# A change to a kernel

A Trainium2 kernel in raw Bass. Each change is traced through the code before it is run; then its result is given, and at the end why.

## The inputs

The reference program's inputs, by name, type and shape:

~~~text
L0_attn_x: float32 [1, 2048, 256]
L0_attn_W_qkv: float32 [256, 768]
L0_attn_W_o: float32 [256, 256]
L0_ffn_w_gate_up: float32 [2048, 256]
L0_ffn_w_proj: float32 [256, 1024]
L1_attn_Wq: float32 [256, 256]
L1_attn_bq: float32 [256]
L1_attn_Wk: float32 [256, 256]
L1_attn_bk: float32 [256]
L1_attn_Wv: float32 [256, 256]
L1_attn_bv: float32 [256]
L1_attn_Wo: float32 [256, 256]
L1_attn_bo: float32 [256]
L1_ffn_w_gate: float32 [256, 1024]
L1_ffn_w_up: float32 [256, 1024]
L1_ffn_w_down: float32 [1024, 256]
~~~

## The kernel

This version passes the check below. Parts that the changes do not touch are left out, as marked.

~~~python
from collections import namedtuple
from contextlib import ExitStack
import numpy as np
import concourse.bass as bass
from concourse import mybir
F32 = mybir.dt.float32
F32R = mybir.dt.float32r
BF16 = mybir.dt.bfloat16
ALU = mybir.AluOpType
ACT = mybir.ActivationFunctionType
AX = mybir.AxisListType
P = 128
TOK = 2048
D = 256
NT = TOK // P
BLK = 512
NB = TOK // BLK
TPB = BLK // P
KD = D // P
HEADS = 16
HD = D // HEADS
HID = 4 * D
NCH = HID // P
# ... lines 24 to 40 left out
def named(g, nc, prefix, names):
    sems = [nc.alloc_semaphore(name=f"{prefix}_{n}") for n in names.split()]
# ... lines 43 to 46 left out
def recycle(nc, g):
    nc.all_engine_barrier()
    nc.clear_and_free_semaphores(g.sems)
    nc.all_engine_barrier()
    g.sems = []
# ... lines 52 to 58 left out
def is_last(b):
    return isinstance(b, int) and b == NB - 1
# ... lines 61 to 72 left out
def dve_normalise(e, g, s, n, b):
# ... lines 74 to 76 left out
    for j in range(TPB):
        ins = e.tensor_scalar(g.xn[:, j, :], g.x[:, ds(b * TPB + j, 1), :].rearrange("p a d -> p (a d)"),
                              g.mv[:, j, 0:1], g.rstd[:, j:j + 1], ALU.subtract, ALU.mult)
# ... lines 80 to 83 left out
def pe_transpose(e, g, s, n, bank):
    e.wait_ge(s.xn, n)
    for k in range(KD):
# ... lines 87 to 89 left out
def act_hi(e, g, s, n, bank, xh=None):
    e.wait_ge(s.tr, n)
    for k in range(KD):
        e.activation((xh or g.xh)[:, k, :], g.ps[:, bank + k, :], ACT.Copy).then_inc(s.xhi, 1)
def dve_lo(e, g, s, n, bank, xh=None, xl=None):
    for k in range(KD):
        e.wait_ge(s.xhi, (n - 1) * KD + k + 1)
        e.tensor_tensor((xl or g.xl)[:, k, :], g.ps[:, bank + k, :], (xh or g.xh)[:, k, :].bitcast(F32),
                        ALU.subtract).then_inc(s.xlo, 1)
def setup_phase(nc, g, a):
    NW = KD * 2 * HID + NCH * D
    C = 512
    with ExitStack() as ctx:
        s = named(g, nc, "set", "cst xin x0 w0 w1 w2 wb ab sums sc big neg mag wh df done misc")
        raw = ctx.enter_context(nc.sbuf_tensor("set_raw", [P, NW], F32))
# ... lines 105 to 115 left out
        def _(e):
            e.dma_start(g.cst[:, :], a["consts"]).then_inc(s.cst, 16)
            xv = a["x"].rearrange("(t p) d -> p t d", p=P)
            for k, sem in enumerate([s.w0, s.w1]):
                e.dma_start(raw[:, k * 2 * HID:(k + 1) * 2 * HID], a["w_gu"][k * P:(k + 1) * P, :]).then_inc(sem, 16)
                if k == 0:
                    e.dma_start(g.x[:, 0:TPB, :], xv[:, 0:TPB, :]).then_inc(s.x0, 16)
            e.dma_start(raw[:, KD * 2 * HID:].rearrange("p (c d) -> p c d", c=NCH),
# ... lines 124 to 130 left out
        def _(e):
# ... lines 132 to 134 left out
            for c in range(n):
                cs = slice(c * C, (c + 1) * C)
                e.wait_ge(s.wh, c + 1)
                e.tensor_tensor(what[:, c % SL, :], what[:, c % SL, :], wb[:, cs], ALU.subtract).then_inc(s.df, 1)
                e.wait_ge(s.df, c + 1)
                e.tensor_tensor(g.wt[:, cs], wb[:, cs], what[:, c % SL, :], ALU.add).then_inc(s.done, 1)
# ... lines 141 to 144 left out
        def _(e):
            for c in range(n):
                part = 2 * HID // C
                if c % part == 0:
                    e.wait_ge([s.w0, s.w1, s.w2][c // part], 16)
                e.activation(wb[:, c * C:(c + 1) * C], raw[:, c * C:(c + 1) * C], ACT.Copy).then_inc(s.wb, 1)
# ... lines 151 to 154 left out
        def _(e):
# ... lines 156 to 165 left out
        def _(e):
            e.wait_ge(s.cst, 16)
            e.tensor_copy(g.identb[:, :], g.ident[:, :])
            e.tensor_copy(ones[:, :], g.cst[:, P + BLK:2 * P + BLK]).then_inc(s.cst, 1)
# ... lines 170 to 174 left out
                if c >= SL:
                    e.wait_ge(s.done, c - SL + 1)
                e.tensor_scalar(what[:, h, :], wb[:, cs], 0.0, 2.0, ALU.is_gt, ALU.mult).then_inc(s.neg, 1)
                e.wait_ge(s.sc, c + 1)
                e.scalar_tensor_tensor(out=mag[:, h, :], in0=sc[:, cs], scalar=257.0 / 512.0, in1=ab[:, cs],
                                       op0=ALU.mult, op1=ALU.is_lt).then_inc(s.big, 1)
                e.wait_ge(s.big, c + 1)
                e.tensor_tensor(mag[:, h, :], mag[:, h, :], sc[:, cs], ALU.mult).then_inc(s.mag, 1)
                e.wait_ge(s.mag, c + 1)
                e.wait_ge(s.neg, c + 1)
                e.scalar_tensor_tensor(out=what[:, h, :], in0=what[:, h, :], scalar=-1.0, in1=mag[:, h, :],
                                       op0=ALU.add, op1=ALU.mult).then_inc(s.wh, 1)
                if c == 3:
                    e.wait_ge(s.x0, 16)
                    dve_stats(e, g, ln, 1, 0)
                if c == 6:
                    dve_normalise(e, g, ln, 1, 0)
                if c == n - 2:
                    dve_lo(e, g, ln, 1, 4)
# ... lines 194 to 204 stand in the diff
        return 0 if is_last(b) else b + 1
    with ExitStack() as ctx:
        s = named(g, nc, name, names)
        def sb(n, shape, dt):
            return ctx.enter_context(nc.sbuf_tensor(f"{name}_{n}", shape, dt))
        h32 = sb("h", [P, 2, GCH, BLK], F32)
        hh, hl = sb("hh", [P, 2, GCH, BLK], F32R), sb("hl", [P, 2, GCH, BLK], F32R)
        sil = sb("silu", [P, 2, BLK], F32)
        if ternary:
            sq = sb("sq", [P, 2, BLK], F32)
            ssq = sb("ssq", [P, 2, BLK], F32)
            ms, inv = sb("ms", [P, TPB], F32), sb("inv", [P, TPB], F32)
            w_up = [g.wt[:, 0:KD * 2 * HID].rearrange("p (k h) -> p k h", k=KD)]
            w_dn = [g.wt[:, KD * 2 * HID:].rearrange("p (c d) -> p c d", c=NCH)]
            terms = [(0, 0), (0, 1)]
            hs = h32
        else:
            ab = sb("abs", [P, 2, GCH, BLK], F32)
            win = sb("win", [P, 6, BLK], BF16)
            rank = sb("rank", [P, GCH, BLK], BF16)
            w_up = [t[:, :].rearrange("p (k h) -> p k h", k=KD) for t in (g.wgu_h, g.wgu_l)]
            w_dn = [t[:, :].rearrange("p (c d) -> p c d", c=NCH) for t in (g.wdn_h, g.wdn_l)]
            terms = [(0, 0), (0, 1), (1, 0)]
            hs = ab
# ... lines 229 to 234 stand in the diff
            return [t[:, ds(b * NCH * WP - NCH * WP + c * WP, WP)] for t in split[0]]
        block = ctx.enter_context(nc.Block())
        @block.tensor
        def _(e):
            def gate_up(b, c):
                n = b * NCH + c
                if not (is_first(b) and c < 3) and c != 1:
                    e.wait_ge(s.mul, n - 1 if c in (0, NCH - 1) else n - 2)
                if ternary and c == 4 and not is_first(b):
                    e.wait_ge(s.ms, b)
                for half in range(2):
                    col = half * HID + c * P
                    for k in range(KD):
                        if c == 0 and half == 0 and not is_first(b):
                            e.wait_ge(s.xlo, b * KD - KD + k + 1)
                        for q, (w, x) in enumerate(terms):
                            ins = e.matmul(g.ps[:, slots[c] + half, :], w_up[w][:, k, col:col + P], xp[x][:, k, :],
                                           start=k == 0 and q == 0, stop=k == KD - 1 and q == len(terms) - 1)
                ins.then_inc(s.gu, 1)
            def down(b, u, tiles=range(TPB)):
# ... lines 255 to 257 left out
                for j in tiles:
                    todo = [(i, w, x) for i in range(GCH) for w, x in terms]
                    for q, (i, w, x) in enumerate(todo):
                        ins = e.matmul(g.ps[:, 6 + j // 2, (j % 2) * D:(j % 2 + 1) * D], hp[x][:, u, i, j * P:(j + 1) * P],
# ... lines 262 to 273 left out
            def body(b):
                for c in range(NCH):
                    gate_up(b, c)
                    if ternary:
# ... lines 278 to 282 left out
                    elif not is_first(b):
                        if c == 4:
                            down(b - 1, 0)
                        if c == NCH - 2 and not is_last(b):
                            down(b - 1, 1, range(TPB // 2))
                        if c == NCH - 1:
                            down(b - 1, 1, range(0 if is_last(b) else TPB // 2, TPB))
# ... lines 290 to 293 left out
            if ternary:
                e.wait_ge(s.xlo, NB * KD)
# ... lines 296 to 300 left out
        def _(e):
# ... lines 302 to 307 left out
            def hi(b, c):
                if not ternary:
# ... lines 310 to 312 left out
                e.activation(hh[:, c // GCH, c % GCH, :], hs[:, c // GCH, c % GCH, :], ACT.Copy).then_inc(s.hhi, 1)
            def side(b, c):
                n = b * NCH + c
                e.wait_ge(s.mul, n + 1)
                if ternary:
                    hi(b, c)
                    if not (is_first(b) and c < 2):
                        e.wait_ge(s.sqc, n - 1)
                    e.activation(sq[:, c % 2, :], h32[:, c // GCH, c % GCH, :], ACT.Square).then_inc(s.sq, 1)
                else:
                    if not is_first(b):
                        e.wait_ge(s.hlo, n - NCH + 1)
                    e.activation(ab[:, c // GCH, c % GCH, :], h32[:, c // GCH, c % GCH, :], ACT.Abs).then_inc(s.abs, 1)
            def body(b):
                for c in range(NCH):
                    if c == NCH - 1 and feeds(b):
                        e.wait_ge(s.gu, b * NCH + NCH)
                        act_hi(e, g, s, b + 1, TB)
                    silu(b, c)
                    if c:
# ... lines 333 to 338 stand in the diff
                        if c == 0 and is_last(b):
                            e.wait_ge(s.wdown, 16)
                        raw, hi_part, _ = weight_piece(b, c)
                        e.activation(hi_part, raw, ACT.Copy).then_inc(s.whi, 1)
                    if not ternary and c == 0 and not is_first(b):
                        for i in range(GCH):
                            hi(b - 1, i)
                    if not ternary and c == GCH and not is_first(b):
                        for i in range(GCH):
                            hi(b - 1, GCH + i)
            blocks_of(e, body)
            side(NB - 1, NCH - 1)
            if not ternary:
                for i in range(NCH):
                    hi(NB - 1, i)
        @block.vector
        def _(e):
            def multiply(b, c):
                n = b * NCH + c
                e.wait_ge(s.silu, n + 1)
                if not is_first(b):
                    e.wait_ge(s.sq if ternary else s.keep, n - NCH + 1)
                e.tensor_tensor(h32[:, c // GCH, c % GCH, :], sil[:, c % 2, :], g.ps[:, slots[c] + 1, :],
                                ALU.mult).then_inc(s.mul, 1)
            def lo(b, c):
                e.wait_ge(s.hhi, b * NCH + c + 1)
                e.tensor_tensor(hl[:, c // GCH, c % GCH, :], h32[:, c // GCH, c % GCH, :],
                                hh[:, c // GCH, c % GCH, :].bitcast(F32), ALU.subtract).then_inc(s.hlo, 1)
            PAIRS = [(0, 1), (0, 2), (0, 3), (1, 2), (1, 3), (2, 3)]
            def choose(b, u, i):
# ... lines 369 to 375 left out
                elif i == 2:
# ... lines 377 to 379 left out
                    e.tensor_tensor(rank[:, 2, :], win[:, 5, :], win[:, 1, :], ALU.subtract)
                    e.tensor_tensor(rank[:, 3, :], win[:, 2, :], win[:, 4, :], ALU.add).then_inc(s.sum, 1)
                else:
                    e.wait_ge(s.sum, un + 1)
                    e.tensor_tensor(rank[:, 0, :], rank[:, 0, :], win[:, 2, :], ALU.add)
                    e.tensor_tensor(rank[:, 1, :], rank[:, 1, :], win[:, 0, :], ALU.subtract)
                    e.tensor_tensor(rank[:, 2, :], rank[:, 2, :], win[:, 3, :], ALU.subtract)
                    e.tensor_tensor(rank[:, 3, :], rank[:, 3, :], win[:, 5, :], ALU.add).then_inc(s.rank, 1)
                    e.wait_ge(s.rank, un + 1)
                    for m, (bound, op) in enumerate([(1.5, ALU.is_gt), (0.5, ALU.is_gt), (-0.5, ALU.is_gt), (1.5, ALU.is_lt)]):
                        e.scalar_tensor_tensor(out=ab[:, u, m, :], in0=rank[:, m, :], scalar=bound, in1=h32[:, u, m, :],
                                               op0=op, op1=ALU.mult).then_inc(s.keep, 1)
            def mean_squares(b):
                e.wait_ge(s.sqs, b + 1)
                e.tensor_scalar(ms[:, :], g.ps[:, TB, 0:TPB], 4.0 / HID, 4.0 * RMS_EPS, ALU.mult, ALU.add).then_inc(s.ms, 1)
            def residual(b):
                if ternary:
                    e.wait_ge(s.inv, b + 1)
                e.wait_ge(s.dn, b + 1)
                for j in range(TPB):
                    xt = g.x[:, ds(b * TPB + j, 1), :].rearrange("p a d -> p (a d)")
                    ins = e.scalar_tensor_tensor(out=xt, in0=g.ps[:, 6 + j // 2, (j % 2) * D:(j % 2 + 1) * D],
                                                 scalar=inv[:, j:j + 1] if ternary else 0.5, in1=xt, op0=ALU.mult, op1=ALU.add)
                ins.then_inc(s.res, 1)
            def body(b):
                for c in range(NCH):
# ... lines 406 to 408 left out
                    if ternary:
# ... lines 410 to 421 left out
                    if feeds(b) and c == 1:
                        if is_last(b):
                            e.wait_ge(s.res, 1)
                        dve_stats(e, g, s, b + 1, following(b))
                    if feeds(b) and c == (3 if ternary else 5):
                        dve_normalise(e, g, s, b + 1, following(b))
                if not ternary and not is_first(b) and not is_last(b):
                    residual(b - 1)
            blocks_of(e, body)
            if ternary:
# ... lines 432 to 441 left out
        def _(e):
            def lo(b, c):
                e.wait_ge(s.hhi, b * NCH + c + 1)
                e.tensor_tensor(hl[:, c // GCH, c % GCH, :], hs[:, c // GCH, c % GCH, :],
                                hh[:, c // GCH, c % GCH, :].bitcast(F32), ALU.subtract).then_inc(s.hlo, 1)
# ... lines 447 to 457 left out
            def split_low(b, pieces):
                for c in pieces:
                    raw, hi_part, lo_part = weight_piece(b, c)
                    e.wait_ge(s.whi, (b - 1) * NCH + c + 1)
                    e.tensor_tensor(lo_part, raw, hi_part.bitcast(F32), ALU.subtract).then_inc(s.wlo, 1)
            def inverse(b):
                e.wait_ge(s.ms, b + 1)
                e.tensor_tensor(inv[:, :], ms[:, :], g.mhalf[:, :], ALU.pow).then_inc(s.inv, 1)
            def body(b):
                if not ternary and not is_first(b):
                    for c in range(GCH):
                        lo(b - 1, c)
                if feeds(b):
                    pool_rstd(e, g, s, b + 1)
                if ternary:
                    sum_squares(b, 0)
                    if split and not is_first(b):
                        split_low(b, range(GCH))
                    if not is_first(b):
                        inverse(b - 1)
                    sum_squares(b, 1)
                    if split and not is_first(b):
                        split_low(b, range(GCH, NCH))
# ... lines 481 to 486 stand in the diff
            else:
                for i in range(NCH):
                    lo(NB - 1, i)
        if out is not None:
            @block.sync
            def _(e):
                for b in range(NB):
                    e.wait_ge(s.res, b + 1)
                    e.dma_start(out.rearrange("(t p) d -> p t d", p=P)[:, b * TPB:(b + 1) * TPB, :],
                                g.x[:, b * TPB:(b + 1) * TPB, :]).then_inc(s.out, 16)
                e.wait_ge(s.out, 16 * NB)
        else:
            @block.sync
            def _(e):
                if split:
                    fetch(e, s.wup, ahead[0:1])
                    fetch(e, s.wdown, ahead[1:2])
                else:
                    fetch(e, s.next, ahead)
                    e.wait_ge(s.next, 16 * len(ahead))
Projections = namedtuple("Projections", "tensor scalar vector gpsimd sync load_k queries_stored parts_stored keys_loaded "
                         "pairs_read values_read")
def projections(nc, g, name, rope, a, sb, splits, small):
# ... lines 510 to 521 stand in the diff
    own = sb("parts", [P, NS if rope else NS - 4, 2, BLK], F32R)
    low = slice(HALF // 2, HALF // 2 + 1)
    if rope:
# ... lines 525 to 531 stand in the diff
    kl = [s.kl0, s.kl1, s.kl2, s.kl3]
    tab = [s.tab0, s.tab1] if rope else []
    def section(sec):
        return sec * HD + (sec == 2) * (g.bias_rows + MROWS)
    def slot(b, m):
        return (b * NM + m) % NS
    def parts(b, m):
        q = slot(b, m)
        if rope:
            return own[:, q, :, :]
        return own[:, q, :, :] if q < NS - 4 else spare[:, 2 * (q - NS + 4):2 * (q - NS + 5), :].bitcast(F32R)
    def stored(b, m):
        return 16 * ((b * NM + m) // NS + 1)
    def tensor(e, first_products):
        def body(b):
            for m in range(NM):
                if rope and not (is_first(b) and m < 2):
                    e.wait_ge(s.za, 2 * (b * NM + m - 1))
                if not rope and not is_first(b):
                    e.wait_ge(s.r1, (b - 1) * NM + m + 1)
                for swapped in range(2 if rope else 1):
                    col = swapped * 3 * D + m * P
                    bank = 2 + 2 * (m % 2) + swapped if rope else 2 + m
                    for k in range(KD):
                        if m == 0 and not swapped and not is_first(b):
                            e.wait_ge(s.xlo, b * KD - KD + k + 1)
                        for q, (w, x) in enumerate(terms):
                            ins = e.matmul(g.ps[:, bank, :], wq[w][:, k, col:col + P], xp[x][b % 2][:, k, :],
                                           start=k == 0 and q == 0, stop=k == KD - 1 and q == len(terms) - 1)
                ins.then_inc(s.qk, 1)
                if is_last(b):
                    first_products(m)
                elif m == 2:
                    pe_transpose(e, g, s, b + 1, 0)
            if not is_first(b):
                e.wait_ge(s.vev, 2 * b)
            for j in range(TPB):
                dst = g.ps[:, 6 + j // 2, (j % 2) * D:(j % 2 + 1) * D]
                todo = [(k, w, x) for k in range(KD) for w, x in terms]
                for q, (k, w, x) in enumerate(todo):
                    ins = e.matmul(dst, xp[x][b % 2][:, k, j * P:(j + 1) * P], wq[w][:, k, 2 * D:3 * D],
                                   start=q == 0, stop=not rope and q == len(todo) - 1)
                if rope:
                    ins = e.matmul(dst, g.one_row[:, :], g.brow[:, 0:D], start=False, stop=True)
                if j % 2:
# ... lines 577 to 583 stand in the diff
            body(b)
    def scalar(e):
        def body(b):
            for m in range(NM):
                if rope:
                    e.wait_ge(s.zc, b * NM + m + 1)
                else:
                    e.wait_ge(s.qk, b * NM + m + 1)
                if b * NM + m >= NS:
                    e.wait_ge(cp[slot(b, m)], stored(b, m) - 16)
                e.activation(parts(b, m)[:, 0, :], z[:, m % 2, :] if rope else g.ps[:, 2 + m, :], ACT.Copy).then_inc(s.p0, 1)
                if m == 2 and not is_last(b):
                    act_hi(e, g, s, b + 1, 0, xh[(b + 1) % 2])
            for v in range(2):
                e.wait_ge(s.v, b * 2 + v + 1)
                e.activation(g.v[:, b * TPB + 2 * v:b * TPB + 2 * v + 2, :, 0:HD],
                             g.ps[:, 6 + v, :].rearrange("p (j h d) -> p j h d", j=2, d=HD), ACT.Copy).then_inc(s.vev, 1)
# ... lines 601 to 607 stand in the diff
        def rotate(b, m):
            n = b * NM + m
            slot = 2 + 2 * (m % 2)
            if m == 0:
                e.wait_ge(tab[b % 2], 32 * (b // 2) + 32)
            e.wait_ge(s.qk, n + 1)
            if not (is_first(b) and m < 2):
                e.wait_ge(s.r1, n - 1)
            e.scalar_tensor_tensor(out=z[:, m % 2, :], in0=g.ps[:, slot, :], scalar=g.bqk[:, m:m + 1], in1=cs[:, b % 2, 0, :],
                                   op0=ALU.add, op1=ALU.mult).then_inc(s.za, 1)
            if not (is_first(b) and m < 2):
                e.wait_ge(s.zc, n - 1)
            e.scalar_tensor_tensor(out=zb[:, m % 2, :], in0=g.ps[:, slot + 1, :], scalar=g.bqk[:, NM + m:NM + m + 1],
                                   in1=cs[:, b % 2, 1, :], op0=ALU.add, op1=ALU.mult).then_inc(s.za, 1)
        def remainder(b, m):
            e.wait_ge(s.p0, b * NM + m + 1)
            e.tensor_tensor(parts(b, m)[:, 1, :], z[:, m % 2, :] if rope else g.ps[:, 2 + m, :],
                            parts(b, m)[:, 0, :].bitcast(F32), ALU.subtract).then_inc(s.r1, 1)
        def body(b):
            for m in range(NM):
                if rope:
                    rotate(b, m)
                    if m == NM - 1 and not is_last(b):
                        dve_lo(e, g, s, b + 1, 0, xh[(b + 1) % 2], xl[(b + 1) % 2])
                    if m:
                        remainder(b, m - 1)
                else:
                    remainder(b, m)
                    if m == 2 and not is_last(b):
                        dve_lo(e, g, s, b + 1, 0, xh[(b + 1) % 2], xl[(b + 1) % 2])
                if not is_last(b) and m == 0:
                    dve_normalise(e, g, s, b + 1, b + 1)
                if is_last(b):
                    first_maxima(m)
            if rope:
                remainder(b, NM - 1)
            if b + 2 < NB:
                dve_stats(e, g, s, b + 2, b + 2)
            if is_last(b):
                for j in range(TPB):
                    first_maxima(NM + j)
        for q, (i, c, m) in enumerate(pieces):
            raw, hi, lo = splits[i]
            e.wait_ge(s.whi, q + 1)
            e.tensor_tensor(lo[:, c:c + m], raw[:, c:c + m], hi[:, c:c + m].bitcast(F32), ALU.subtract).then_inc(s.wlo, 1)
        dve_stats(e, g, s, 1, 1)
        if rope:
            one = g.one_col[0:HALF // 2 + 1, :]
            e.tensor_copy(g.one_row[:, :], one.broadcast_to([HALF // 2 + 1, P]))
            e.tensor_scalar(g.brow[:, :], one.broadcast_to([HALF // 2 + 1, 2 * D]), 0.0, None, ALU.mult).then_inc(s.brow, 1)
            e.wait_ge(s.sm, 16 * len(small))
            e.wait_ge(s.brow, 1)
            e.tensor_copy(g.brow[0:1, :], brow_raw[0:1, :]).then_inc(s.brow, 1)
# ... lines 661 to 667 stand in the diff
        e.memset(g.v[:, :, :, HD:HD + 1], 1.0).then_inc(s.vinit, 1)
        def body(b):
            if not is_last(b):
                pool_rstd(e, g, s, b + 1)
            for m in range(NM if rope else 0):
                e.wait_ge(s.za, 2 * (b * NM + m + 1))
                e.tensor_tensor(z[:, m % 2, :], z[:, m % 2, :], zb[:, m % 2, :], ALU.add).then_inc(s.zc, 1)
        for b in range(NB):
            body(b)
    def load_k(e, b):
        for c in range(NM // 2, NM):
            e.wait_ge(cp[slot(b, c)], stored(b, c))
        for sec in range(SECS):
            src = a["qk_scratch"][K_PARTS[sec], 1, :, ds(b * BLK, BLK)].rearrange("(h r d) t -> r d h t", r=2, d=HD)
            for r in range(2):
                row = r * HALF + section(sec)
                e.dma_start(g.kt[row:row + HD, :, ds(b * BLK, BLK)].bitcast(F32), src[r]).then_inc(kl[b], 16)
    def sync(e, first_queries):
        def tables(b):
            for t in range(2):
                e.dma_start(cs[:, b % 2, t, :], a["rope"][t, :, ds(b * BLK, BLK)]).then_inc(tab[b % 2], 16)
# ... lines 689 to 695 stand in the diff
                        a["kx"][8 - g.bias_rows:].rearrange("x (h r) t -> r x h t", r=2)[r]).then_inc(s.vtab, 16)
        for b in range(NB):
            if rope and b < NB - 1:
                if b:
                    e.wait_ge(s.za, 2 * NM * b)
                else:
                    e.wait_ge(s.brow, 4)
                tables(b + 1)
            for m in range(NM):
                e.wait_ge(s.r1, b * NM + m + 1)
                dst = a["qk_scratch"][:, m // 2, m % 2 * P:(m % 2 + 1) * P, b * BLK:(b + 1) * BLK]
                e.dma_start(dst.rearrange("a p t -> p a t"), parts(b, m).bitcast(F32)).then_inc(cp[slot(b, m)], 16)
                if b == 1 and m == 0:
                    load_k(e, 0)
                if b == 1 and m == 1:
                    first_queries(e, 0)
                if b == 2 and m == 0:
                    first_queries(e, 1)
        first_queries(e, 2)
# ... lines 715 to 717 left out
    def parts_stored(e):
        for n in range(NM * NB - NS, NM * NB):
            e.wait_ge(cp[slot(n // NM, n % NM)], stored(n // NM, n % NM))
# ... lines 721 to 724 left out
    def pairs_read(e):
        if rope:
# ... lines 727 to 732 left out
    return Projections(tensor, scalar, vector, gpsimd, sync, load_k, queries_stored, parts_stored, keys_loaded,
                       pairs_read, values_read)
def attention_phase(nc, g, name, rope, a, qx, splits, small):
    names = "ql qnext qrest amm mx cfin cm cp ct ctc cdma st ex pv ose ot ri"
    with ExitStack() as ctx:
        s = named(g, nc, name, names)
        def sb(n, shape, dt, c=ctx):
            return c.enter_context(nc.sbuf_tensor(f"{name}_{n}", shape, dt))
        qt = sb("qt", [P, NPAIR, BLK], F32R)
# ... lines 742 to 746 left out
        ctt = sb("ct", [MROWS * HG, BLK], F32R)
        with ExitStack() as before:
            kv = projections(nc, g, f"{name}_kv", rope, a, lambda n, shape, dt: sb(f"kv_{n}", shape, dt, before), splits, small)
        mrow = XROW + g.bias_rows
        PB = 3
        osb = sb("o", [P, BLK], F32)
        rinv = sb("rinv", [P, TPB, HG], F32)
        pr = sb("probs", [P, PB, HG, BLK], F32)
# ... lines 755 to 760 left out
        for qb, _ in STEPS:
# ... lines 762 to 784 left out
        def max_item(k):
# ... lines 786 to 789 left out
            return st, qb, p, t, c, BLK if c < qb else (t + 1) * P
# ... lines 791 to 795 left out
        def pv_halves(off):
            w = BLK - off
            return [(off, off + w // 2), (off + w // 2, BLK)] if w > 2 * P else [(off, BLK), None]
        def slot_bank(r):
            return SB + 2 * (r % 2)
        def ahead(i):
# ... lines 802 to 804 left out
        def _(e):
# ... lines 806 to 808 left out
            def open_slot():
                if free[ring % 2] is not None:
                    e.wait_ge(*free[ring % 2])
                elif ring:
                    kv.values_read(e)
                else:
                    kv.pairs_read(e)
# ... lines 816 to 820 left out
            def max_products(k, bank=None):
# ... lines 822 to 824 left out
                if k == mbase[st]:
# ... lines 826 to 829 left out
                    if hg == 0:
                        kv.keys_loaded(e, qb)
# ... lines 832 to 842 left out
                for x in range(2):
                    e.matmul(g.ps[:, bank + x, 0:w], qt[rows_of(x), pair, t * P:(t + 1) * P],
                             g.kt[rows_of(x), pair, c * BLK:c * BLK + w], start=c < qb, stop=True,
# ... lines 846 to 849 left out
            def first_products(i):
                for k in ahead(i):
                    max_products(k, 0)
            def scores(un, half):
# ... lines 854 to 858 left out
                for x in range(2):
# ... lines 860 to 868 left out
                    e.matmul(g.ps[:, i % SB, off:BLK], g.kt[rows_of(x), hp, kt * P:(kt + 1) * P],
                             qt[rows_of(x), hp, off:BLK], start=u >= TPB, stop=True,
                             skip_group_check=u < TPB).then_inc(s.st, 1)
            def values(un, half):
# ... lines 873 to 887 left out
                if hi == BLK:
# ... lines 889 to 905 left out
            kv.tensor(e, first_products)
# ... lines 907 to 926 left out
        def _(e):
# ... lines 928 to 948 left out
            def first_maxima(i):
                for k in ahead(i):
                    maxima(k, 0)
            def normalise(st):
                nonlocal ring, read
                if st == 0:
                    kv.parts_stored(e)
# ... lines 956 to 966 left out
            kv.vector(e, first_maxima)
# ... lines 968 to 984 left out
        def _(e):
            kv.gpsimd(e)
            cr = crow[:, :, :].rearrange("p t (r a h) -> p a h r t", r=2, a=MROWS)
            whole, rest = [t[:, :, :].rearrange("p (h r) t -> p h r t", r=2) for t in (cneg, crem)]
            for st in range(NS):
# ... lines 990 to 994 left out
                e.tensor_tensor(rest, whole, cr[:, 0], ALU.subtract).then_inc(s.cp, 1)
# ... lines 996 to 998 left out
                e.tensor_tensor(cr[:, 2], rest, cr[:, 1], ALU.subtract).then_inc(s.cfin, 1)
        @block.scalar
        def _(e):
            kv.scalar(e)
            ring = EARLY - mbase[1]
            def rows(st, bank):
                e.wait_ge(s.ct, st + 1)
                if st:
                    e.wait_ge(s.cdma, 32 * st)
                psb = g.ps[:, bank, :].bitcast(BF16)
                e.activation(ctt[:, :], psb[0:MROWS * HG, 0:BLK], ACT.Copy).then_inc(s.ctc, 1)
            def exps(un, half):
                st, u = where(un)
                off = key_tile(st, u)[1]
                for x in range(2):
                    h = 2 * half + x
                    i = 4 * un + h
                    e.wait_ge(s.st, i + 1)
                    if h == 0 and un >= PB:
                        e.wait_ge(s.pv, un - PB + 1)
                    e.activation(pr[:, un % PB, h, off:BLK], g.ps[:, i % SB, off:BLK], ACT.Exp,
                                 scale=HD ** -0.5).then_inc(s.ex, 1)
            def copy_out(st):
                e.wait_ge(s.pv, first[st + 1])
                if st:
                    e.wait_ge(s.ot, st)
                e.activation(osb[:, :], g.ps[:, OB, :], ACT.Copy).then_inc(s.ose, 1)
            rows(0, slot_bank(ring))
            ring = due(0) - mbase[1] + 1
            for p in range(PLACES):
                if p < 2 * UNITS:
                    exps(p // 2, p % 2)
                ring += due(p + 1) - due(p)
                for st in range(1, NS):
                    if p == row_place(st):
                        rows(st, slot_bank(ring))
                        ring += 1
                for st in range(NS - 1):
                    if p == out_place(st):
                        ring += 1
                    if p == 2 * first[st + 1] + LAG - 1:
                        copy_out(st)
            copy_out(NS - 1)
        @block.sync
        def _(e):
            def load_q(qb, hg, n, loaded):
                pairs, toks = slice(hg // 2, (hg + n) // 2), slice(qb * BLK, (qb + 1) * BLK)
                for sec in range(SECS):
                    src = a["qk_scratch"][Q_PARTS[sec], 0, hg * HD:(hg + n) * HD, toks].rearrange("(h r d) t -> r d h t", r=2, d=HD)
                    for r in range(2):
                        row = r * HALF + sec * HD + (sec == 2) * (g.bias_rows + MROWS)
# ... lines 1050 to 1059 left out
            def first_queries(e, part):
                if part == 0:
                    kv.queries_stored(e, 0)
# ... lines 1063 to 1067 left out
            kv.sync(e, first_queries)
            rows(0)
            for st in range(NS):
# ... lines 1071 to 1073 left out
                if st < NB - 1:
                    kv.load_k(e, st + 1)
                if qb < NB - 1:
# ... lines 1077 to 1082 left out
                    kv.queries_stored(e, qb + 1)
                    load_q(qb + 1, hg * HG, HG, s.ql)
            e.wait_ge(s.cdma, 32 * NS)
def project_phase(nc, g, name, bias, loads=()):
    with ExitStack() as ctx:
        s = named(g, nc, name, "tr xhi xlo o res" + (" w0 w1 whi wlo" if loads else ""))
        ln = named(g, nc, name + "_ln", LN_SEMS)
        def sb(n, shape, dt):
            return ctx.enter_context(nc.sbuf_tensor(f"{name}_{n}", shape, dt))
        yh, yl = sb("yh", [P, 2, KD, BLK], F32R), sb("yl", [P, 2, KD, BLK], F32R)
        wo = [t[:, :].rearrange("p (k n) -> p k n", k=KD) for t in (g.wo_h, g.wo_l)]
        yp = [yh, yl]
        C = 1024
        splits = [(loads[0][2], g.wgu_h, g.wgu_l), (loads[1][2], g.wdn_h, g.wdn_l)] if loads else []
        cuts = [(i, slice(c, c + C)) for i, (raw, _, _) in enumerate(splits) for c in range(0, raw.shape[1], C)]
        block = ctx.enter_context(nc.Block())
        @block.tensor
        def _(e):
            yv = g.y[:, :, :].rearrange("p (b a t) c -> p b a t c", b=NB, a=NG)
            def transposes(b):
                if b >= 2:
                    e.wait_ge(s.xlo, (b - 1) * KD)
                for a in range(NG):
                    k, r = a // (NG // KD), a % (NG // KD) * HG * HD
# ... lines 1107 to 1110 left out
            def project(b):
                e.wait_ge(s.xlo, b * KD + KD)
                for j in range(TPB):
                    if b:
                        e.wait_ge(s.res, (b - 1) * TPB + j + 1)
                    todo = [(k, w, x) for k in range(KD) for w, x in [(0, 0), (0, 1), (1, 0)]]
                    for q, (k, w, x) in enumerate(todo):
                        ins = e.matmul(g.ps[:, 4 + j, 0:D], yp[x][:, b % 2, k, j * P:(j + 1) * P], wo[w][:, k, :],
                                       start=q == 0, stop=not bias and q == len(todo) - 1)
                    if bias:
                        ins = e.matmul(g.ps[:, 4 + j, 0:D], g.one_row[:, :], g.brow[:, D:2 * D], start=False, stop=True)
# ... lines 1122 to 1130 left out
        def _(e):
            for b in range(NB):
# ... lines 1133 to 1135 left out
                for k in range(KD):
                    e.activation(yh[:, b % 2, k, :], g.ps[:, 2 * (b % 2) + k, :], ACT.Copy).then_inc(s.xhi, 1)
                if loads and b >= 2:
                    e.wait_ge((s.w0, s.w1)[b - 2], 16)
                    for i, cut in cuts:
                        if i == b - 2:
                            raw, hi, _ = splits[i]
                            e.activation(hi[:, cut], raw[:, cut], ACT.Copy).then_inc(s.whi, 1)
# ... lines 1144 to 1146 left out
        def _(e):
            pool_rstd(e, g, ln, 1)
            for q, (i, cut) in enumerate(cuts):
                raw, hi, lo = splits[i]
                e.wait_ge(s.whi, q + 1)
                e.tensor_tensor(lo[:, cut], raw[:, cut], hi[:, cut].bitcast(F32), ALU.subtract).then_inc(s.wlo, 1)
            if cuts:
                e.wait_ge(s.wlo, len(cuts))
        @block.vector
        def _(e):
            def low_parts(b):
                for k in range(KD):
                    e.wait_ge(s.xhi, b * KD + k + 1)
                    e.tensor_tensor(yl[:, b % 2, k, :], g.ps[:, 2 * (b % 2) + k, :], yh[:, b % 2, k, :].bitcast(F32),
                                    ALU.subtract).then_inc(s.xlo, 1)
            low_parts(0)
            for b in range(NB):
# ... lines 1164 to 1167 left out
                for j in range(TPB):
                    e.wait_ge(s.o, b * TPB + j + 1)
                    xt = g.x[:, b * TPB + j, :]
                    e.tensor_tensor(xt, g.ps[:, 4 + j, 0:D], xt, ALU.add).then_inc(s.res, 1)
# ... lines 1172 to 1178 left out
        def _(e):
            for i, sem in enumerate([s.w0, s.w1] if loads else []):
# ... lines 1181 to 1184 left out
def build(nc, a, out):
    with ExitStack() as ctx:
        def sb(n, shape, dt, c=ctx):
            return c.enter_context(nc.sbuf_tensor(n, shape, dt))
        g = Shared()
        g.sems = []
        g.ps = ctx.enter_context(nc.psum_tensor("psum", [P, 8, 512], F32))
        g.x = sb("x_resident", [P, NT, D], F32)
        g.xh, g.xl, g.xn = sb("xh", [P, KD, BLK], F32R), sb("xl", [P, KD, BLK], F32R), sb("xn", [P, TPB, D], F32)
        g.cst = sb("consts", [P, 2 * P + BLK], F32)
        g.tri = sb("tri", [P, 4 * P], BF16)
        g.ident = g.cst[:, 0:P]
        g.identb = sb("identb", [P, P], BF16)
        g.mhalf, g.one_col, g.one_row = sb("mhalf", [P, TPB], F32), sb("one_col", [P, 1], F32), sb("one_row", [HALF // 2 + 1, P], F32R)
        g.stats, g.mv = sb("stats", [P, TPB, 6], F32), sb("mv", [P, TPB, 2], F32)
        g.var, g.rstd, g.fence = sb("var", [P, TPB], F32), sb("rstd", [P, TPB], F32), sb("fence", [P, 4], F32)
        g.y = sb("y", [P, NB * NG * TPB, HG * HD], F32)
        raw = g.y[:, :, :].rearrange("p a c -> p (a c)")
        def kmajor(ap):
            return ap.rearrange("(k p) n -> p k n", p=P)
        def attention_loads(rope):
            n = KD * (5 if rope else 3) * D
            names = ("w_qkv1", "w_o1") if rope else ("w_qkv", "w_o")
            return [(kmajor(a[names[0]]), (KD, n // KD), raw[:, 0:n]), (kmajor(a[names[1]]), (KD, D), raw[:, n:n + KD * D])]
        def attention(name, rope, c):
# ... lines 1210 to 1216 stand in the diff
                g.kt = sb(f"{name}_kt", [P, NPAIR, TOK], F32R, c2)
                attention_phase(nc, g, f"{name}_att", rope, a, a["qx_rope"] if rope else a["qx_alibi"],
                                [raw[:, 0:n], raw[:, n:n + KD * D]],
                                [(g.bqk[:, :], a["b_qk"])] if rope else [])
        def ffn_weights(c, tag):
            g.wgu_h, g.wgu_l = sb(f"wgu_h{tag}", [P, KD * 2 * HID], F32R, c), sb(f"wgu_l{tag}", [P, KD * 2 * HID], F32R, c)
# ... lines 1223 to 1242 stand in the diff
            with ExitStack() as c2:
                raw_up, raw_down = sb("raw_up2", [P, KD * 2 * HID], F32, c2), sb("raw_down2", [P, NCH * D], F32, c2)
                project_phase(nc, g, "l1_out", True, [gate_up_load[:2] + (raw_up[:, :],), down_load + (raw_down[:, :],)])
            ffn_phase(nc, g, "ffn1b", False, out)
def shape_constants():
    f32 = np.float32
    bf = np.dtype("bfloat16")
    ident = np.eye(P, dtype=f32)
    q, k = np.arange(P)[:, None], np.arange(P)[None, :]
    mask = np.zeros((P, BLK), f32)
    mask[:, BLK - P:] = np.where(k > q, f32(NEG), f32(0))
    groups = (q // GROUP == k // GROUP).astype(f32)
    consts = np.concatenate([ident, mask, groups], axis=1)
    later = np.where(q > k, f32(NEG), f32(0)).astype(f32)
    tri = np.concatenate([np.concatenate([m[c * HALF:(c + 1) * HALF]] * 2, axis=0) for m in (ident, later) for c in range(2)], axis=1)
    slope = (f32(4) * f32(2) ** (f32(-8) / np.arange(1, HEADS + 1, dtype=f32))).astype(f32)
    high = (slope.view(np.uint32) & np.uint32(0xFFFFF000)).view(f32)
    pos = np.arange(TOK)
    places = (pos // P * P).astype(f32), (pos % P).astype(f32)
# ... lines 1262 to 1264 left out
    for n, p in enumerate([high, slope - high]):
        for m, place in enumerate(places):
# ... lines 1267 to 1272 left out
    rope = np.stack([np.tile(np.cos(angle).T, (P // HD, 1)), np.tile((np.sin(angle) * sign).T, (P // HD, 1))])
    return {"consts": consts, "tri": tri.astype(bf), "in_kx": kx, "in_qx_alibi": qx,
            "in_qx_rope": np.zeros((MROWS, HEADS, TOK), f32), "rope": rope.astype(f32)}
def kernel(**inputs):
# ... lines 1277 to 1281 left out
    def members(w):
        return w.reshape(2, P, 4, -1).transpose(0, 2, 1, 3).reshape(HID, -1)
    arrays = shape_constants()
    arrays["x"] = i["L0_attn_x"].reshape(TOK, D)
# ... lines 1286 to 1291 left out
    swap = _np.arange(D) ^ 1
# ... lines 1293 to 1297 left out
    arrays["b_row"] = _np.concatenate([i["L1_attn_bv"], i["L1_attn_bo"]]).reshape(1, 2 * D)
    arrays = {n: _np.ascontiguousarray(v) for n, v in arrays.items()}
    nc = _bacc.Bacc("TRN2", target_bir_lowering=False, num_devices=1)
    a = {n: nc.dram_tensor(f"in_{n}", v.shape, _mybir.dt.from_np(v.dtype), kind="ExternalInput").ap() for n, v in arrays.items()}
    a["qk_scratch"] = nc.dram_tensor("qk_scratch", (2, 2, D, TOK), F32, kind="Internal").ap()
    for n in ("kx", "qx_alibi", "qx_rope"):
        a[n] = nc.dram_tensor(n, arrays[f"in_{n}"].shape, F32, kind="Internal").ap()
    out = nc.dram_tensor("out_x", (TOK, D), _mybir.dt.float32, kind="ExternalOutput").ap()
    build(nc, a, out)
    r = _run(nc, [{f"in_{n}": v for n, v in arrays.items()}], core_ids=[0])
    return r.results[0]["out_x"].reshape(1, TOK, D)
~~~

## The check

Each version is built for the chip and then run in the instruction-level simulator with its race detector on. The run must end, and the outputs must be finite and agree with the reference within bounds. A version can fail by a data race, a semaphore race, a deadlock, NaN or inf, wrong values, a read of memory that it has not written, or a refusal by the build. The simulator fills memory that was never written with NaN and refuses most reads of bytes that still belong to an earlier tile. The race detector takes semaphore waits and drains, with what follows from them, as order. Queue order serves between TensorE's matmuls and transposes, except in the row-tile case below; on another engine it does not order a compute instruction's write after an earlier compute instruction's read, whatever the distance. It also counts as data races, when nothing orders them, two engines on one PSUM bank and 32-partition quadrant, reads included; two matmuls from different row tiles of one tiling mode into one bank and quadrant; and two Pool instructions in which different Q7 cores both read or both write the same 16 partitions, the cores being counted from each operand's start partition. A wait on an engine's compute instruction covers its earlier compute instructions. Most reads of SBUF or PSUM bytes last written under another tensor's name are refused, padding included.

## Change 1, to the kernel above

~~~diff
--- before.py
+++ after.py
@@ -194,11 +194,11 @@
 def fetch(e, sem, loads):
     for dram, dims, raw in loads:
         e.dma_start(raw.rearrange("p (k n) -> p k n", k=dims[0]), dram).then_inc(sem, 16)
-def ffn_phase(nc, g, name, ternary, out=None, ahead=(), split=None):
+def ffn_phase(nc, g, name, ternary, out=None, ahead=(), split=None, final=()):
     names = LN_SEMS + " gu silu mul hhi hlo dnh dn res"
     names += " sq sqc sqs ms inv" if ternary else " abs cmp sum rank keep"
     names += " out" if out is not None else " next"
-    names += " wup wdown whi wlo" if split else ""
+    names += " wup wdown whi wlo" if split else " ahi alo" if final else ""
     def feeds(b):
         return out is None or not is_last(b)
     def following(b):
@@ -229,6 +229,7 @@
         slots, TB = (0, 2, 4, 0, 2, 4, 0, 4), 2
         xp, hp = [g.xh, g.xl], [hh, hl]
         WP = 2 * BLK // GCH
+        finals = [[t[:, c:c + BLK] for t in group] for group in final for c in range(0, group[0].shape[1], BLK)]
         def weight_piece(b, c):
             if is_last(b):
                 return [t[:, c * WP:(c + 1) * WP] for t in split[1]]
@@ -333,6 +334,11 @@
                         side(b, c - 1)
                     elif not is_first(b):
                         side(b - 1, NCH - 1)
+                    if is_last(b) and c < len(finals):
+                        if c == 0:
+                            e.wait_ge(s.next, 16 * len(ahead))
+                        raw, hi_part, _ = finals[c]
+                        e.activation(hi_part, raw, ACT.Copy).then_inc(s.ahi, 1)
                     if split and not is_first(b):
                         if c == 0 and not isinstance(b, int):
                             e.wait_ge(s.wup, 16)
@@ -481,6 +487,10 @@
                 elif not is_first(b):
                     for c in range(GCH, NCH):
                         lo(b - 1, c)
+                if is_last(b):
+                    for c, (raw, hi_part, lo_part) in enumerate(finals):
+                        e.wait_ge(s.ahi, c + 1)
+                        e.tensor_tensor(lo_part, raw, hi_part.bitcast(F32), ALU.subtract).then_inc(s.alo, 1)
             blocks_of(e, body)
             if ternary:
                 inverse(NB - 1)
@@ -510,12 +520,17 @@
     NS = 6
     names = LN_SEMS + " sm whi wlo qk p0 r1 v vev vtab vinit cp0 cp1 cp2 cp3 cp4 cp5 kl0 kl1 kl2 kl3" + (" za zc tab0 tab1 brow" if rope else "")
     s = named(g, nc, name, names)
-    xh, xl = [g.xh, sb("xh", [P, KD, BLK], F32R)], [g.xl, sb("xl", [P, KD, BLK], F32R)]
     n_w = KD * (5 if rope else 3) * D
-    wqkv_h, wqkv_l = sb("w_h", [P, n_w], F32R), sb("w_l", [P, n_w], F32R)
+    if rope:
+        wqkv_h, wqkv_l = (g.wt[:, i * n_w:(i + 1) * n_w] for i in range(2))
+        second = g.wt[:, 2 * n_w:2 * n_w + KD * BLK].rearrange("p (k t) -> p k t", k=KD)
+    else:
+        second = sb("xh", [P, KD, BLK], F32R)
+        wqkv_h, wqkv_l = (t[:, :] for t in (sb("w_h", [P, n_w], F32R), sb("w_l", [P, n_w], F32R)))
+    xh, xl = [g.xh, second], [g.xl, sb("xl", [P, KD, BLK], F32R)]
     NM = 4
     C = 1024
-    splits = [(splits[0], wqkv_h, wqkv_l), (splits[1], g.wo_h, g.wo_l)]
+    splits = [] if rope else [(splits[0], wqkv_h, wqkv_l), (splits[1], g.wo_h, g.wo_l)]
     pieces = [(i, c, min(C, raw.shape[1] - c)) for i, (raw, _, _) in enumerate(splits) for c in range(0, raw.shape[1], C)]
     first_pieces = sum(1 for i, _, _ in pieces if i == 0)
     spare = g.y[:, :, :].rearrange("p a c -> p (a c)").rearrange("p (s n) -> p s n", n=BLK)
@@ -525,7 +540,7 @@
         brow_raw = spare[0:HALF // 2 + 1, 6, :]
         small = small + [(brow_raw[0:1, :], a["b_row"]), (brow_raw[low, :], a["b_row"])]
         z, zb, cs = spare[:, 0:2, :], spare[:, 2:4, :], spare[:, 4:8, :].rearrange("p (b t) n -> p b t n", b=2)
-    wq = [t[:, :].rearrange("p (k n) -> p k n", k=KD) for t in (wqkv_h, wqkv_l)]
+    wq = [t.rearrange("p (k n) -> p k n", k=KD) for t in (wqkv_h, wqkv_l)]
     xp = [xh, xl]
     terms = [(0, 0), (0, 1), (1, 0)]
     cp = [s.cp0, s.cp1, s.cp2, s.cp3, s.cp4, s.cp5]
@@ -577,7 +592,8 @@
                     ins.then_inc(s.v, 1)
                 if is_last(b):
                     first_products(NM + j)
-        e.wait_ge(s.wlo, first_pieces)
+        if pieces:
+            e.wait_ge(s.wlo, first_pieces)
         if rope:
             e.wait_ge(s.brow, 4)
         for b in range(NB):
@@ -601,7 +617,8 @@
         for i, c, m in pieces:
             raw, hi, _ = splits[i]
             e.activation(hi[:, c:c + m], raw[:, c:c + m], ACT.Copy).then_inc(s.whi, 1)
-        e.wait_ge(s.wlo, len(pieces))
+        if pieces:
+            e.wait_ge(s.wlo, len(pieces))
         for b in range(NB):
             body(b)
     def vector(e, first_maxima):
@@ -661,7 +678,6 @@
             e.tensor_copy(g.brow[low, :], brow_raw[low, :]).then_inc(s.brow, 1)
             e.wait_ge(s.brow, 3)
             e.tensor_tensor(g.brow[low, :], brow_raw[low, :], g.brow[low, :].bitcast(F32), ALU.subtract).then_inc(s.brow, 1)
-            e.wait_ge(s.wlo, len(pieces))
         for b in range(NB):
             body(b)
     def gpsimd(e):
@@ -689,7 +705,6 @@
         for dst, src in small:
             e.dma_start(dst, src).then_inc(s.sm, 16)
         if rope:
-            e.wait_ge(s.wlo, len(pieces))
             tables(0)
         for r in range(2):
             e.dma_start(g.kt[r * HALF + XROW:r * HALF + XROW + g.bias_rows + MROWS, :, :].bitcast(F32),
@@ -1210,7 +1225,6 @@
             g.bias_rows = 0 if rope else 8
             g.krows = SECS * HD + g.bias_rows + MROWS
             n = KD * (5 if rope else 3) * D
-            g.wo_h, g.wo_l = sb(f"{name}_wo_h", [P, KD * D], F32R, c), sb(f"{name}_wo_l", [P, KD * D], F32R, c)
             if rope:
                 g.bqk, g.brow = sb("bqk", [P, 8], F32, c), sb("brow", [HALF // 2 + 1, 2 * D], F32R, c)
             with ExitStack() as c2:
@@ -1223,20 +1237,23 @@
             g.wdn_h, g.wdn_l = sb(f"wdn_h{tag}", [P, NCH * D], F32R, c), sb(f"wdn_l{tag}", [P, NCH * D], F32R, c)
         gate_up_load = (kmajor(a["w_gu1"]), (KD, 2 * HID), raw)
         down_load = (kmajor(a["w_dn1"]), (NCH, D))
+        g.wt = sb("w_ternary", [P, KD * 2 * HID + NCH * D], F32R)
+        g.wo_h, g.wo_l = sb("wo_h", [P, KD * D], F32R), sb("wo_l", [P, KD * D], F32R)
+        setup_phase(nc, g, a)
+        ffn_phase(nc, g, "ffn0a", True, ahead=attention_loads(False))
         with ExitStack() as c:
-            g.wt = sb("w_ternary", [P, KD * 2 * HID + NCH * D], F32R, c)
-            setup_phase(nc, g, a)
-            ffn_phase(nc, g, "ffn0a", True, ahead=attention_loads(False))
             attention("l0", False, c)
-            project_phase(nc, g, "l0_out", False)
+        project_phase(nc, g, "l0_out", False)
+        with ExitStack() as c:
+            ffn_weights(c, 1)
             with ExitStack() as c2:
-                ffn_weights(c2, 1)
-                with ExitStack() as c3:
-                    raw_down = sb("raw_down1", [P, NCH * D], F32, c3)
-                    ffn_phase(nc, g, "ffn0b", True, ahead=[gate_up_load, down_load + (raw_down[:, :],)],
-                              split=[(raw, g.wgu_h, g.wgu_l), (raw_down[:, :], g.wdn_h, g.wdn_l)])
-                recycle(nc, g)
-                ffn_phase(nc, g, "ffn1a", False, ahead=attention_loads(True))
+                raw_down = sb("raw_down1", [P, NCH * D], F32, c2)
+                ffn_phase(nc, g, "ffn0b", True, ahead=[gate_up_load, down_load + (raw_down[:, :],)],
+                          split=[(raw, g.wgu_h, g.wgu_l), (raw_down[:, :], g.wdn_h, g.wdn_l)])
+            recycle(nc, g)
+            n = KD * 5 * D
+            ffn_phase(nc, g, "ffn1a", False, ahead=attention_loads(True),
+                      final=[(raw[:, 0:n], g.wt[:, 0:n], g.wt[:, n:2 * n]), (raw[:, n:n + KD * D], g.wo_h[:, :], g.wo_l[:, :])])
         with ExitStack() as c:
             attention("l1", True, c)
             ffn_weights(c, 2)
~~~

### Trace

1. The hunks in order.
- `ffn_phase` gains `final`, with semaphores `ahi`, `alo`.
- `finals` cuts each triple (raw, high, low) into pieces of BLK=512 columns.
- ACT in the last block copies piece c to its high part.
- Pool in the last block subtracts to make the low part.
- `projections`: for rope, `wqkv_h`, `wqkv_l` and the second `xh` become slices of `g.wt`; `splits` is empty, and the `wlo` waits on PE and ACT become conditional.
- The `wlo` waits on DVE and before `tables(0)` on sync go.
- `build`: `g.wt`, `g.wo_h`, `g.wo_l` live for the whole kernel; ffn1a receives `final`.

2. Shapes. `g.wt` has KD*2*HID + NCH*D = 4096+2048 = 6144 columns. For rope n_w = 2*5*256 = 2560, so the parts take 0:2560 and 2560:5120, and `second` takes 5120:6144, exactly KD*BLK=1024. `finals` has 5 pieces from the first triple and 1 from the second (KD*D=512), 6 in all, below NCH=8, so `c < len(finals)` reaches each piece. The `ahi` ends at 6. Raw ends at column 3072 of the 4096 in `g.y`. All fit.

3. Operands. `wq` now calls `t.rearrange` on slices; the other branch supplies `t[:, :]`, and `hi[:, c:c + m]` still slices. `second` is a 3-D view, indexed `[:, k, :]` and bitcast like other views. `(xh or g.xh)` now tests a view for truth, which is true unless the class defines otherwise. ACT reads F32 and writes F32R in SBUF; Pool reads two SBUF operands, no PSUM. All start at partition 0, so each Q7 core keeps its own 16 partitions, and the pieces are disjoint columns.

4. Is raw loaded when ACT reads it? ffn1a has no `split`, so sync does `fetch(e, s.next, ahead)`: two DMAs, 32 in all. ACT waits `16 * len(ahead)` = 32 at c=0. The Trainium skill's DMA page warns that intermediate counts of a shared semaphore say nothing; only the full total is used here. Closed by that wait.

5. Can Pool's new waits block ACT? Last block b=3. Pool first does `lo(2, 0..3)`, `pool_rstd`, `lo(2, 4..7)`, then the finals, waiting `ahi` 1..6. ACT at c=0 gives `ahi` 1 and then `hi(2, 0..3)`; at c=4 it gives 5 and then `hi(2, 4..7)`; at c=5 it gives 6. ACT's `side(3, c)` waits `hlo` >= 16+c+1; for side(3,4), called at c=5, that is 21, `lo(2,4)`, which stands before the finals on Pool. ACT's next-block `act_hi` at c=7 needs the normalise, whose `pool_rstd` also stands before the finals. `lo(3, i)` comes after the finals, and its `hi(3, i)` comes after ACT's body. No cycle.

6. Is the block index an integer there? `is_last` demands an int; if `blocks_of` rolls the middle blocks into a loop, the last is still traced as an int, as `weight_piece` requires. `finals` is empty elsewhere, so no other phase touches `ahi`.

7. No instruction waits on `alo`. Does Pool's last low part reach PE in l1? After the finals Pool issues `lo(3, 0..7)` with `hlo` up to 32. PE's last `down` multiplies `hl`, so it must wait for `hlo`; that wait line is left out (255 to 257). A wait on those later Pool instructions covers the finals, and Pool's `ahi` waits cover ACT's copies. PE therefore holds both before it leaves the phase.

8. Removed waits. DVE's `z` (columns 0:1024 of `g.y`) and sync's `tables(0)` (columns 2048:3072) overwrite raw, now read in ffn1a rather than here. They need the phase boundary. Do boundaries order sync against engines? ffn0b's sync starts `fetch(e, s.wup, ...)` into `g.y` with no wait, though l0_out's PE read `g.y`; the passing code rests on the same boundary. By step 7 the reads are finished for PE before it. Closed. `brow_raw` sits at column 3072 and beyond raw, and `tables(1)` still waits `s.brow` 4.

9. Lifetimes of `g.wt`. ffn0b is its last ternary reader; `recycle` barriers follow, then ffn1a, which uses `wgu`/`wdn`. `second` is written by `act_hi` for block 1 before PE reads it, with PE waiting `xlo`. Names stay `w_ternary`, `wo_h`, `wo_l` from write to read. `wo` is written by l0 before l0_out and by ffn1a before l1_out. Closed.

10. Space. Base: x 16384, xh/xl 8192, xn 4096, consts 3072, tri 1024, identb 256, y 16384, small about 710: about 50,120. To this come `g.wt` 24,576 and wo_h/wo_l 4,096, and ffn1b adds bqk/brow 2,080, weights 49,152, h 16,384, hh/hl 32,768, silu 4,096, abs 16,384, win 6,144, rank 4,096: about 209,900 of about 212,800 (about 208 KiB). For l1's projection peak, wt's 24,576 replaces second xh 4,096 + w_h/w_l 20,480: exactly the same total as before. ffn1a, with wt and wo already alive, is unchanged. Setup gains 4,096 for wo with tensors left out, so its total cannot be formed.

11. The overlay in l1 moves. `before` now holds xl (0:4096) and parts (4096:28672), and osb, rinv, probs come after it closes. If the allocator reuses from the bottom, probs lie at about 2112:26688, so unit 0 lies over part slots 0 and 1, whose stores of n=12, 13 go out by sync DMA. Formerly probs lay over xh, xl and weights only. Does ACT's first `exps` follow those DMA reads? ACT waits `s.st` alone; PE's `scores` waits are partly left out.

12. Testing step 11 against l0: there xh, xl, w take 20,480 bytes and parts 20480:28672, while probs unit 2 spans 18496:26688. Unit 2 is below `PB` reuse and has the same `s.st` wait, so l0 already relies on some order between part stores and probs. The likely carrier is the row DMA: `rows(0)` is issued after `kv.sync`, and the scores read the rows it brings into `qt`. The Trainium skill says that within one queue of one SDMA engine a later completion guarantees earlier descriptors finished reading; across engines it promises nothing. The deciding lines are left out; the same lines serve unit 0. It stays the one open risk, not a shown fault.

13. xl under osb and probs: its last reader is PE in the projections, before PE's scores, which ACT awaits. Closed by `e.wait_ge(s.st, i + 1)`.

14. Weighing. Shapes, counts, waits and space close. The riskiest new access is probs over the part slots, resting on the order l0 already uses; next is raw's reuse by `tables(0)`, closed by the later `hlo` wait and the phase boundary. A pass is forecast; if it fails, a data race on the part slots is the likeliest form.

Verdict before the run: it passes the check (chance of passing: 73 in 100).

### Result

The version failed with a data race.

~~~text
RaceCondition: Single-core race (core 0)
WRITE(l1_att_probs) without proper synchronization with prior op READ(l1_att_kv_parts) that updates l1_att_kv_cp0 to 48, but this WRITE only waited on l1_att_kv_cp0 >= 32 since its last clear or decrement (640 increments before that are not counted). The prior op is SDMA packets on HWDGE queue of SP (qSPDynamicHW) engines 0,1,2,3,4,5,6,7,8,9,10,11,12,13,14,15 (#257 on engine 0).
Prior Instruction I-20740 :  SP DMACopy wait:S[l1_att_kv_r1]>=13 out=[dt.float32@qk_scratch_set+1536:[[2048, 128], [1048576, 2], [1, 512]]] in=[dt.float32@l1_att_kv_parts_set:[[6144, 128], [512, 2], [1, 512]]] queue=qSPDynamicHW mode=Copy oob_is_err=True cce_op=AluOpType.bypass single_packet=False ant_dge_precooked=True  update:S[l1_att_kv_cp0]+=16
Current Instruction I-19143 : ACT Activation wait:S[l1_att_st]>=1 out=[dt.float32@l1_att_probs_set:[[6144, 128], [1, 512]]] in=[dt.float32@psum_set:[[4096, 128], [1, 512]], 0, 0.25, 0] func=ActivationFunctionType.Exp  update:S[l1_att_ex]++1
~~~

## Trying a fix

Step 11 names this fault. The prior DMA is the store of n=12 from slot 0, raising `l1_att_kv_cp0` to 48; ACT's 32 is its earlier wait before refilling that slot. A `kv.parts_stored(e)` before ACT's first `exps` supplies 48 and covers the other slots under `probs`.

~~~diff
--- before.py
+++ after.py
@@ -1040,4 +1040,5 @@
                 e.activation(osb[:, :], g.ps[:, OB, :], ACT.Copy).then_inc(s.ose, 1)
             rows(0, slot_bank(ring))
+            kv.parts_stored(e)
             ring = due(0) - mbase[1] + 1
             for p in range(PLACES):
~~~

ACT waits for the final totals of all six `cp` semaphores, 48 on slots 0 to 3 and 32 on slots 4 and 5, so every part store precedes `probs`. Those stores need only DVE's remainders, which need no exponential, so no cycle is likely. No space or count changes. The remaining risk is a later tensor, among the left-out lines, over the parts, or a fault in the output phase that this race hid. Chance of passing: 85 in 100.

The patched version passed the check.

The run confirms that the patch cures the fault in the simulator; the patched version was not run on a chip. "Those stores need only DVE's remainders" is too narrow: sync issues them in program order, behind `load_k`, `first_queries` and `tables` with their waits. The wait is wider than unit 0 needs: it covers all six slots, though unit 0 lies over two in l1. It also runs in l0, where change 1 left the overlap of `probs` with the part slots as it was.

## Why change 1 failed

The check decides this: its detector takes semaphore waits and drains, with what follows from them, as order, and the message shows no such path from the read to the write. Before the change, disjoint bytes protected these lines, not a wait: `parts` began at 28672, above the end of `probs`. Chip harm is unclear: the Trainium skill's DMA page denies FIFO completion per issuing engine, and whether a later wait covers these reads is not shown.

The trace in hindsight. Step 11 reached the right store and slot, and asked the right question. Step 12 went wrong: "the same lines serve unit 0" carried l0's order over from unit 2 to unit 0, though by its own numbers l0 overlaps only from byte 20480, two units later. What protects l0 there is not settled by the printed lines; in the patched version `kv.parts_stored(e)` on ACT runs in l0 too, so its part stores are ordered before `probs` as well.

Its proposed carrier, the row DMA, was never shown to use every ring of the store, nor tied to a wait on `cp0`. Listing the printed waits on `cp` would have helped: ACT stops at 32, `load_k` takes only `range(NM // 2, NM)`, so never n=12, and `parts_stored` is called by DVE in `normalise`. None is an ACT wait for 48. In the printed lines block 3's query part is wanted only by the `load_q(qb + 1, ...)` of qb = 2, so nothing printed makes the first scores wait for it.

Step 14 then named the failure exactly but ranked it as unlikely.

To carry over. When a change alters a scoped set of tensors, recompute which later tensors fall on each of them, and for every DMA store that may still be reading there find what orders the new write after that read. For a store issued by sync and a new write by a compute engine, as here, that is a wait for the count that the store's completion brings, on the writing engine or before something it waits for, or a waited-for completion of later writes on every ring that the store used.
